# A change to a kernel

A Trainium2 kernel in raw Bass. Each change is traced through the code before it is run; then its result is given, and at the end why.

## The inputs

From the reference program:

~~~python
kernel_name = 'mk_gnn_preln_d2_gnn_r8_6b074a'
~~~

The reference program's inputs, by name, type and shape:

~~~text
x: float32 [1250, 512]
src: int32 [21250]
dst: int32 [21250]
edge_attr_128: float32 [21250, 128]
L0_gnn_Wl0: float32 [512, 512]
L0_gnn_bl0: float32 [512]
L0_gnn_Wr0: float32 [512, 512]
L0_gnn_Wl1: float32 [512, 512]
L0_gnn_bl1: float32 [512]
L0_gnn_Wr1: float32 [512, 512]
L1_gnn_W1: float32 [512, 640]
L1_gnn_b1: float32 [512]
L1_gnn_W2: float32 [512, 512]
L1_gnn_b2: float32 [512]
L1_gnn_W_ih: float32 [1536, 512]
L1_gnn_W_hh: float32 [1536, 512]
L1_gnn_b_ih: float32 [1536]
L1_gnn_b_hh: float32 [1536]
L1_gnn_gamma: float32 [512]
L1_gnn_beta: float32 [512]
L1_gnn_run_mean: float32 [512]
L1_gnn_run_var: float32 [512]
~~~

## The kernel

This version passes the check below. Parts that the changes do not touch are left out, as marked.

~~~python
import concourse.bass as bass
from concourse import mybir
from contextlib import ExitStack
P = 128
N = 1250
D = 512
ED = 128
E = 21250
NT = -(-N // P)
NP = NT * P
LAST = N - (NT - 1) * P
KC = D // P
ET = -(-E // P)
FULL = E // P
TAIL = E - FULL * P
U = 3
TC = 172
ROWS2 = ET - P
EPS = 1e-5
# ... lines 20 to 33 stand in the diff
EB = 4
MB = 3
JOBS = []
for _c in range(NT):
    if _c < 2 * KC:
# ... lines 39 to 69 left out
def build_gnn(nc, x, src, dst, edge_attr, Wl0, bl0, Wr0, Wl1, bl1, Wr1, W1, b1, W2, b2, W_ih, W_hh,
              b_ih, b_hh, gamma, beta, run_mean, run_var, out, p_table, h_stash, xh_stash):
    f32, f32r, f16, i32 = mybir.dt.float32, mybir.dt.float32r, mybir.dt.float16, mybir.dt.int32
    ALU, ACT, AX = mybir.AluOpType, mybir.ActivationFunctionType, mybir.AxisListType
    weight_rows = {"Wl0": Wl0, "Wr0": Wr0, "Wl1": Wl1, "Wr1": Wr1, "W1a": W1, "W2": W2}
    for g, gate in enumerate("rzn"):
        weight_rows["ih_" + gate] = W_ih[g * D:(g + 1) * D, :]
        weight_rows["hh_" + gate] = W_hh[g * D:(g + 1) * D, :]
    with ExitStack() as ctx:
        KB = 1024
        top = [nc.sbuf_base + (-nc.sbuf_base) % 32]
        def region(nbytes):
            at = top[0]
# ... lines 83 to 85 left out
        class Part:
            def __init__(self, start, nbytes):
                self.at, self.end = start, start + nbytes
# ... lines 89 to 97 left out
        def part(nbytes):
            return Part(region(nbytes), nbytes)
        misc = part(13 * KB + KB // 4)
        ident = misc("ident", [P, P], f32)
        iota = misc("iota", [P, P], f32)
# ... lines 103 to 109 stand in the diff
        mv = misc("mv", [P, NT, 2], f32)
        ln = misc("ln", [P, 6, NT], f32)
        rstd = misc("rstd", [P, NT], f32)
        shift = misc("shift", [P, NT], f32)
        w1b_at = misc.at
        W1b_hi = misc("W1b_hi", [P, D], f32r)
        W1b_lo = misc("W1b_lo", [P, D], f32r)
        W1b_done = Part(w1b_at, 4 * KB)
# ... lines 118 to 127 stand in the diff
        feat = part(40 * KB)
        feat_at = feat.at
        hT_hi = feat("hT_hi", [P, NT, D], f32r)
        hT_lo = feat("hT_lo", [P, NT, D], f32r)
        x1 = Part(feat_at, 20 * KB)("x1", [P, NT, D], f32)
# ... lines 133 to 140 left out
        AT = sage("AT", [P, NT, NP], f32)
# ... lines 142 to 152 left out
        rows = Part(big, 50 * KB)
        dst_i = rows("dst_i", [P, 2, P], i32)
        src_i = rows("src_i", [P, 2, P], i32)
        real_i = rows("real_i", [P, P], i32)
        dst_f = rows("dst_f", [P, 2, P], f32)
        src_f = rows("src_f", [P, 2, P], f32)
        real_f = rows("real_f", [P, P], f32)
        ends = rows("ends", [P, 4], f32)
# ... lines 161 to 168 stand in the diff
        chunk_lo = rows("chunk_lo", [16, 1], f32)
        chunk_hi = rows("chunk_hi", [16, 1], f32)
        reach = rows("reach", [16, 4], f32)
        line = rows("line", [1, 8, 32], f32)
        line_i = rows("line_i", [1, 2, 32], i32)
        def inside(at, nbytes):
            return Part(big + int(at * KB), int(nbytes * KB))
        before = inside(0, 20)
# ... lines 177 to 183 stand in the diff
        eaT_hi = [edge(f"eaT_hi{j}", [P, 4 * P], f32r) for j in range(2)]
# ... lines 185 to 193 stand in the diff
        RT_lo = inside(0, 20)("RT_lo", [P, KC, NP], f32r)
        RT_hi = inside(46, 20)("RT_hi", [P, KC, NP], f32r)
        in_ta = inside(20, 4)
        ta = [in_ta(f"ta{j}", [P, D], f32) for j in range(2)]
        gru = inside(24, 22)
# ... lines 199 to 207 left out
        gathered = [in_xs(f"gathered{j}", [P, 2 * D], f32) for j in range(GB)]
# ... lines 209 to 219 left out
        bias = part(10 * KB)
# ... lines 221 to 229 left out
        ps = ctx.enter_context(nc.psum_tensor("ps", [P, 8 * D], f32))
        bank = [ps[:, b * D:(b + 1) * D] for b in range(8)]
        psA = [ps[:, 0:3 * D], ps[:, 3 * D:6 * D]]
        psT = [bank[6], bank[7]]
        psQ = [ps[:, 0:2 * D], ps[:, 2 * D:4 * D]]
        names = """idx_zero idx_loaded x_loaded const ends_made tables ends_bcast tile_tables
            reach_made reach_T tab_ready tab2_ready hot_ready hot_used counts_done counts_out ln_stats ln_sqrt ln_ready
# ... lines 237 to 252 stand in the diff
        block = ctx.enter_context(nc.Block())
        class Visits:
            def __init__(self, eng):
                self.eng, self.base, self.at = eng, [], []
            def load(self, c):
                if not self.at:
                    self.at.append(self.eng.value_load(tab[0:1, 16:17], min_val=1, max_val=700))
                while len(self.base) <= c:
                    k = len(self.base)
                    self.base.append(self.eng.value_load(tab[0:1, k:k + 1], min_val=-U * 700, max_val=ET))
                    self.at.append(self.eng.value_load(tab[0:1, 17 + k:18 + k], min_val=2, max_val=700))
            def of(self, c):
                self.load(c)
                return self.base[c], self.at[c], self.at[c + 1]
# ... lines 267 to 283 stand in the diff
            for t, a in ((dst_i, dst), (src_i, src)):
                sp.dma_start(t[:, 0, :], a[0:P * P].rearrange("(t p) -> t p", p=P)).then_inc(S["idx_loaded"], 16)
                sp.dma_start(t[0:FULL - P, 1, :], a[P * P:FULL * P].rearrange("(t p) -> t p", p=P))\
                  .then_inc(S["idx_loaded"], 16)
            sp.dma_start(dst_i[FULL - P:FULL - P + 1, 1, P - TAIL:P], dst[FULL * P:E].unsqueeze(0))\
              .then_inc(S["idx_loaded"], 16)
            sp.dma_start(src_i[FULL - P:FULL - P + 1, 1, :], src[E - P:E].unsqueeze(0)).then_inc(S["idx_loaded"], 16)
            sp.dma_start(real_i[0:FULL - P, :], dst[P * P:FULL * P].rearrange("(t p) -> t p", p=P))\
              .then_inc(S["idx_loaded"], 16)
            sp.dma_start(real_i[FULL - P:FULL - P + 1, :], dst[E - P:E].unsqueeze(0)).then_inc(S["idx_loaded"], 16)
            def stage_weights(w):
                if STAGED.index(w):
                    sp.wait_ge(S["tr_pe"], LAST_JOB[STAGED[STAGED.index(w) - 1]] + 1)
                rows_of = weight_rows[w]
                sp.dma_start(stage[:, :, 0:rows_of.shape[1]], rows_of.rearrange("(b p) k -> p b k", p=P))\
                  .then_inc(S["staged"], 16)
            sp.wait_ge(S["idx_loaded"], 16 * 8)
            stage_weights("Wl0")
            sp.wait_ge(S["x_loaded"], 32)
            for t, a in ((bl0_b, bl0), (bl1_b, bl1), (b1_b, b1), (G_b, run_var), (B_b, beta),
                         (za[0], gamma), (za[1], run_mean)):
                sp.dma_start(t[:, :], a.partition_broadcast(P)).then_inc(S["bias_loaded"], 16)
# ... lines 306 to 309 left out
            stage_weights("W2")
            sp.wait_ge(S["x1_made"], NT)
            for t, a in ((br_b, b_ih[0:D]), (bz_b, b_ih[D:2 * D]), (za[0], b_hh[0:D]), (za[1], b_hh[D:2 * D])):
                sp.dma_start(t[:, :], a.partition_broadcast(P)).then_inc(S["gate_bias"], 16)
            stage_weights("hh_r")
# ... lines 315 to 338 stand in the diff
            for w in ("ih_n", "hh_n", "ih_z", "hh_z"):
                stage_weights(w)
            for n in range(NT):
                size = P if n < NT - 1 else LAST
                if n >= 2:
                    sp.wait_ge(S["z_diff"], n - 1)
                else:
                    sp.wait_ge(S["n_made"], NT - 1 + n)
                sp.dma_start(te[n % 2][:, :], h_stash[:, n, :]).then_inc(h_loaded[n % 2], 16)
                if n >= 2:
                    sp.wait_ge(S["z_out"], n - 1)
                sp.dma_start(tf[n % 2][:, :], xh_stash[:, n, :]).then_inc(xh_loaded[n % 2], 16)
                if n >= 1:
                    sp.wait_ge(S["z_out"], n)
                    sp.dma_start(out[(n - 1) * P:n * P, :], tc[(n - 1) % 2][:, :])\
                      .then_inc(out_stored[(n - 1) % 2], 16)
            sp.wait_ge(S["z_out"], NT)
            sp.dma_start(out[(NT - 1) * P:N, :], tc[(NT - 1) % 2][0:LAST, :]).then_inc(out_stored[(NT - 1) % 2], 16)
            for j in range(2):
                sp.wait_ge(out_stored[j], 16 * (NT // 2))
        @block.gpsimd
        def _(pool):
            chain = [0]
            def link(ins):
                chain[0] += 1
                ins.then_inc(S["pool_chain"], 1)
                pool.wait_ge(S["pool_chain"], chain[0])
# ... lines 366 to 368 left out
            link(pool.affine_select(out=ident[:, :], in_=ident[:, :], compare_op=ALU.not_equal, fill=1.0,
                                    base=0, pattern=[[-1, P]], channel_multiplier=1))
# ... lines 371 to 380 left out
            pool.iota(iota16[:, :], pattern=[[1, NP]], base=0, channel_multiplier=0,
                      allow_small_or_imprecise_dtypes=True)
            pool.iota(iota[:, :], pattern=[[1, P]], base=0, channel_multiplier=0,
                      allow_small_or_imprecise_dtypes=True)
            pool.iota(window[:, :], pattern=[[P, NW]], base=0, channel_multiplier=0,
# ... lines 386 to 393 stand in the diff
                pool.tensor_tensor(xt[:, n, :], x1[:, n, :], h2[:, n, :], ALU.add).then_inc(S["xh_made"], 1)
            pool.memset(Racc[:, :, :], 0.0).then_inc(S["racc_zero"], 1)
# ... lines 396 to 427 stand in the diff
                pool.wait_ge(S["n_hn"], n + 1)
                pool.tensor_tensor(ta[n % 2][:, :], ta[n % 2][:, :], rn[:, n, :], ALU.mult).then_inc(S["n_mul"], 1)
                pool.wait_ge(S["n_mul"], n + 1)
                pool.tensor_tensor(ta[n % 2][:, :], ta[n % 2][:, :], bin_b[:, :], ALU.add).then_inc(S["n_bias"], 1)
            for n in range(NT):
# ... lines 433 to 439 left out
                pool.tensor_tensor(tf[n % 2][:, :], tf[n % 2][:, :], B_b[:, :], ALU.add).then_inc(S["z_base"], 1)
        @block.scalar
        def _(act):
# ... lines 443 to 476 left out
            def make_h(c):
# ... lines 478 to 481 left out
                act.activation(ht[c % 2][:, :], xt[:, c, :], ACT.Relu, bias=shift[:, c:c + 1],
                               scale=rstd[:, c:c + 1]).then_inc(S["h_made"], 1)
# ... lines 484 to 486 left out
            for c in range(NT):
                visits.load(c)
                act.wait_ge(S["counts_done"], c + 1)
                counts = psA[c % 2][:, 0:NP].rearrange("p (s d) -> p s d", s=NT)
# ... lines 491 to 514 left out
            for n in range(NT):
# ... lines 516 to 520 left out
                act.activation(ht[n % 2][:, :], za[n % 2][:, :], ACT.Relu).then_inc(S["g_made"], 1)
# ... lines 522 to 543 left out
            act.wait_ge(S["sv_done"], 2 * NT)
            def make_h2(n):
                act.activation(h2[:, n, :], x1[:, n, :], ACT.Relu, bias=shift[:, n:n + 1],
                               scale=rstd[:, n:n + 1]).then_inc(S["h2_made"], 1)
# ... lines 548 to 556 stand in the diff
                act.activation(eaT_hi[q % 2][:, 0:w], psT[q % 2][:, 0:w], ACT.Copy).then_inc(S["ea_hi"], 1)
            def relu_messages(n):
# ... lines 559 to 575 stand in the diff
                if g >= 2:
                    act.wait_ge(S["R_T"], g - 1)
                act.activation(Rtmp[g % 2][:, :], bank[4], ACT.Copy).then_inc(S["R_out"], 1)
            make_h2(0)
# ... lines 580 to 592 left out
                act.dma_start(h_stash[:, n, :], h2[:, n, :]).then_inc(S["h_stored"], 16)
                if n >= 2:
                    store_p(n - 2)
            store_p(NT - 2)
# ... lines 597 to 627 stand in the diff
                act.activation(RT_hi[:, 2 * half:2 * half + 2, nb * D:nb * D + w],
                               Racc[:, 2 * half:2 * half + 2, nb * D:nb * D + w], ACT.Copy).then_inc(S["RT_hi"], 1)
            for i in range(3 * KC):
                nb, oc = i // KC, i % KC
                act.wait_ge(S["agg_f"], i + 1)
                act.wait_ge(S["agg_done"], KC * (nb + 1))
                w = min(D, NP - nb * D)
                act.activation(RT_hi[:, oc, nb * D:nb * D + w], ta[i % 2][:, 0:w], ACT.Copy).then_inc(S["agg_hi"], 1)
                if i == 3:
                    act.wait_ge(S["RT_lo"], 6)
# ... lines 638 to 661 left out
        def _(dve):
            chain = [0]
            def link(ins):
                chain[0] += 1
                ins.then_inc(S["dve_chain"], 1)
                dve.wait_ge(S["dve_chain"], chain[0])
# ... lines 668 to 700 left out
            dve.tensor_copy(srcF[:, :], psT[0][:, 256:256 + TC]).then_inc(S["tile_tables"], 1)
# ... lines 702 to 717 left out
            dve.scalar_tensor_tensor(tab[0:1, 0:NT], line[0:1, 4, 15:15 + NT], -float(U), line[0:1, 0, 0:NT],
                                     ALU.mult, ALU.add).then_inc(S["tab_ready"], 1)
            link(dve.tensor_scalar(base_b[:, :], gends[:, 0, :], float(BASE_MAX), None, ALU.min))
            link(dve.tensor_tensor(gends[:, 2, :], gends[:, 1, :], base_b[:, :], ALU.subtract))
# ... lines 722 to 739 stand in the diff
            def ln_finish(k):
                a, b = LN_CHUNKS[k]
                dve.wait_ge(S["ln_sqrt"], k + 1)
                link(dve.reciprocal(ln[:, 2, a:b], ln[:, 1, a:b]))
# ... lines 744 to 749 left out
            def lo_part(name, k):
# ... lines 751 to 759 left out
                dve.tensor_tensor(lo, i, hi.bitcast(f32), ALU.subtract).then_inc(S["tr_lo"], 1)
# ... lines 761 to 764 left out
            for c in range(NT):
                base, v0, v1 = visits.of(c)
# ... lines 767 to 842 left out
            for n in range(NT):
# ... lines 844 to 848 left out
                if n < NT - 1:
                    last = stats(n)
                if n < KC:
                    lo_part("W1a", n)
                if n == KC:
                    lo_part("W1b", 0)
                if n == NT - 3:
# ... lines 856 to 864 stand in the diff
                dve.tensor_tensor(eaT_lo[q % 2][:, 0:w], psT[q % 2][:, 0:w], eaT_hi[q % 2][:, 0:w].bitcast(f32),
# ... lines 866 to 887 stand in the diff
                dve.tensor_scalar(diag[c % 2][:, :], ident[:, :], cnt[:, c:c + 1], None, ALU.mult)\
                   .then_inc(S["diag_made"], 1)
            def cntb_copy(q):
                w = min(D, NP - q * D)
                dve.wait_ge(S["cntb_done"], min(NT, KC * (q + 1)))
                dve.tensor_copy(cntb[:, q * D:q * D + w], bank[(3, 4, 2)[q]][:, 0:w]).then_inc(S["cntb_out"], 1)
            lo_part("h2", 0)
            lo_part("h2", 1)
            dve.memset(ones_f[:, :], 1.0).then_inc(S["diag_made"], 1)
# ... lines 897 to 900 left out
            for n in range(NT):
# ... lines 902 to 910 left out
                dve.tensor_tensor(va[n % 2][:, :], bank[n % 2], b1_b[:, :], ALU.add).then_inc(S["p_made"], 1)
                if n == KC:
                    dve.wait_ge(S["gate_bias"], 64)
                    dve.tensor_tensor(br_b[:, :], br_b[:, :], za[0][:, :], ALU.add)
                    link(dve.tensor_tensor(bz_b[:, :], bz_b[:, :], za[1][:, :], ALU.add))
                    cntb_copy(0)
                if n == 2 * KC:
                    cntb_copy(1)
# ... lines 919 to 960 stand in the diff
                dve.wait_ge(S["RT_hi"], i + 1)
                dve.tensor_tensor(RT_lo[:, 2 * half:2 * half + 2, nb * D:nb * D + w],
                                  Racc[:, 2 * half:2 * half + 2, nb * D:nb * D + w],
                                  RT_hi[:, 2 * half:2 * half + 2, nb * D:nb * D + w].bitcast(f32), ALU.subtract)\
                   .then_inc(S["RT_lo"], 1)
            def agg_lo(i):
                nb, oc = i // KC, i % KC
                w = min(D, NP - nb * D)
                dve.wait_ge(S["agg_hi"], i + 1)
                dve.tensor_tensor(RT_lo[:, oc, nb * D:nb * D + w], ta[i % 2][:, 0:w],
                                  RT_hi[:, oc, nb * D:nb * D + w].bitcast(f32), ALU.subtract)\
                   .then_inc(S["agg_lo"], 1)
            for i in range(3 * KC):
                nb, oc = i // KC, i % KC
                w = min(D, NP - nb * D)
                dve.wait_ge(S["agg_done"], i + 1)
                if i >= 2:
                    dve.wait_ge(S["agg_lo"], i - 1)
                dve.scalar_tensor_tensor(ta[i % 2][:, 0:w], cntb[:, nb * D:nb * D + w], b2col[:, oc:oc + 1],
                                         bank[2 + i % 4][:, 0:w], ALU.mult, ALU.add).then_inc(S["agg_f"], 1)
# ... lines 981 to 1037 left out
        def _(pe):
# ... lines 1039 to 1041 left out
            for q, (lo, hi) in enumerate(((0, 2), (1, 3))):
                pe.matmul(psT[1][:, q * 256:q * 256 + P], ends_w[:, lo, :], ident[:, :], start=True, stop=True)
                last = pe.matmul(psT[1][:, q * 256 + P:q * 256 + ET], ends_w[0:ROWS2, hi, :],
                                 ident[0:ROWS2, 0:ROWS2], start=True, stop=True)
            last.then_inc(S["ends_bcast"], 1)
            for q, rows_f in enumerate((dst_f, src_f)):
                pe.transpose(psT[0][:, q * 256:q * 256 + P], rows_f[:, 0, :], ident[:, :])
                last = pe.transpose(psT[0][:, q * 256 + P:q * 256 + TC], rows_f[0:two, 1, :], ident[0:two, 0:two])
# ... lines 1050 to 1053 left out
            def job(name, k):
# ... lines 1055 to 1059 left out
                for b in range(KC):
# ... lines 1061 to 1068 left out
                    last = pe.transpose(psT[j % 2][:, b * P:(b + 1) * P], i, ident[:, :])
                last.then_inc(S["tr_pe"], 1)
            def product(o, lhs, rhs, start=True, stop=True):
                for kc in range(KC):
                    for p, (a, b) in enumerate(((0, 0), (0, 1), (1, 0))):
                        last = pe.matmul(o, lhs[a](kc), rhs[b](kc), start=start and kc == 0 and p == 0,
# ... lines 1075 to 1089 left out
            for c in range(NT):
                if c >= 2:
                    pe.wait_ge(S["counts_out"], c - 1)
                A = psA[c % 2]
                for q in range(3):
                    pe.matmul(A[:, q * D:(q + 1) * D], zeros16[:, 0:P], zeros16[:, :], start=True, stop=False)
                base, v0, v1 = visits.of(c)
# ... lines 1097 to 1104 left out
                for q in range(3):
                    last = pe.matmul(A[:, q * D:(q + 1) * D], zeros16[:, 0:P], zeros16[:, :], start=False, stop=True)
# ... lines 1107 to 1118 left out
            def product_sv(layer, n):
# ... lines 1120 to 1129 left out
                with pe.If(exact > 0):
                    for s in range(NT):
                        last = pe.matmul(o, AT[:, s, n * P:(n + 1) * P], u_all[:, s, :],
                                         start=s == 0, stop=s == NT - 1)
                    last.then_inc(S["sv_done"], 1)
                with pe.Else():
                    for s in range(NT):
                        pe.matmul(o, AT_r[:, s, n * P:(n + 1) * P], u_hi[:, s, :], start=s == 0, stop=False)
                        last = pe.matmul(o, AT_r[:, s, n * P:(n + 1) * P], u_lo[:, s, :],
# ... lines 1139 to 1167 left out
            def transpose_edges(q):
                pairs = range(2 * q, min(2 * q + 2, NPAIR))
                for n in pairs:
                    pe.wait_ge(ea_loaded[n % EB], 16 * (n // EB + 1))
# ... lines 1172 to 1178 stand in the diff
            def multiply_edges(n):
                q = n // 2
                hi, lo = (t[q % 2][:, n % 2 * 2 * P:(n % 2 + 1) * 2 * P] for t in (eaT_hi, eaT_lo))
# ... lines 1182 to 1188 stand in the diff
                    last = pe.matmul(o, lo[:, e], W1b_hi[:, :], start=False, stop=True)
# ... lines 1190 to 1211 stand in the diff
                if g:
                    pe.wait_ge(S["R_added"], g)
# ... lines 1214 to 1222 stand in the diff
            job_h2(0)
            for n in range(NT):
                if n + 1 < NT:
                    job_h2(n + 1)
# ... lines 1227 to 1229 left out
                if n >= 2:
                    pe.wait_ge(S["p_made"], n - 1)
                product(bank[n % 2], nodes(hT, n), weights("W1a")).then_inc(S["p_done"], 1)
                pe.wait_ge(S["diag_made"], n + 2)
                pe.matmul(bank[(3, 4, 2)[n // KC]][:, (n % KC) * P:(n % KC + 1) * P], ones_f[:, :],
                          diag[n % 2][:, :], start=True, stop=True).then_inc(S["cntb_done"], 1)
# ... lines 1236 to 1284 stand in the diff
                state_part(1, kc)
            w2 = slot[SLOT["W2"]]
            for i in range(3 * KC):
                nb, oc = i // KC, i % KC
                w = min(D, NP - nb * D)
                if i >= 4:
                    pe.wait_ge(S["agg_f"], i - 3)
                for kc in range(KC):
                    if oc == 0 and kc % 2 == 0:
                        pe.wait_ge(S["RT_lo"], 2 * nb + kc // 2 + 1)
                    for p, (a, b) in enumerate(((0, 0), (0, 1), (1, 0))):
                        last = pe.matmul(bank[2 + i % 4][:, 0:w], w2[a][:, kc, oc * P:(oc + 1) * P],
                                         RT[b][:, kc, nb * D:nb * D + w], start=kc == 0 and p == 0,
                                         stop=kc == KC - 1 and p == 2)
                last.then_inc(S["agg_done"], 1)
# ... lines 1300 to 1305 left out
            pe.wait_ge(S["tr_lo"], LAST_JOB["ih_r"] + 1)
            pe.wait_ge(S["agg_f"], 3 * KC)
            pe.wait_ge(S["agg_lo"], 3 * KC)
# ... lines 1309 to 1359 left out
    args.append(nc.dram_tensor("p_table", (NP, D), f32, kind="Internal").ap())
# ... lines 1361 to 1365 left out
~~~

## The check

Each version is built for the chip and then run in the instruction-level simulator with its race detector on. The run must end, and the outputs must be finite and agree with the reference within bounds. A version can fail by a data race, a semaphore race, a deadlock, NaN or inf, wrong values, a read of memory that it has not written, or a refusal by the build. The simulator fills memory that was never written with NaN and refuses most reads of bytes that still belong to an earlier tile. The race detector takes semaphore waits and drains, with what follows from them, as order. Queue order serves between TensorE's matmuls and transposes, except in the row-tile case below; on another engine it does not order a compute instruction's write after an earlier compute instruction's read, whatever the distance. It also counts as data races, when nothing orders them, two engines on one PSUM bank and 32-partition quadrant, reads included; two matmuls from different row tiles of one tiling mode into one bank and quadrant; and two Pool instructions in which different Q7 cores both read or both write the same 16 partitions, the cores being counted from each operand's start partition. A wait on an engine's compute instruction covers its earlier compute instructions. Most reads of SBUF or PSUM bytes last written under another tensor's name are refused, padding included.

## Change 1, to the kernel above

~~~diff
--- before.py
+++ after.py
@@ -20,14 +20,11 @@
 NG = 14
 GT = 12
 GP = GT // 2
-NPAIR = (ET - 1) // 2
+NPAIR = -(-ET // 2)
 NQUAD = -(-NPAIR // 2)
 PAIRS_OF = [min(GP, NPAIR - g * GP) for g in range(NG)]
-WHOLE = 2
-def whole(n):
-    return n % GP == WHOLE
-def parted(n):
-    return sum(not whole(i) for i in range(n))
+def tiles_of(n):
+    return min(2, ET - 2 * n)
 BASE_MAX = NP - P
 NW = 10
 GB = 5
@@ -103,7 +100,6 @@
         srcI = misc("srcI", [P, TC], i32)
         dstF = misc("dstF", [P, TC], f32)
         tab = misc("tab", [1, 32], i32)
-        ea_row = misc("ea_row", [1, TC], i32)
         cnt = misc("cnt", [P, NT], f32)
         rcnt = misc("rcnt", [P, NT], f32)
         bn6 = misc("bn6", [P, NT, 6], f32)
@@ -118,10 +114,9 @@
         bin_b = W1b_done("bin_b", [P, D], f32)
         bhn_b = W1b_done("bhn_b", [P, D], f32)
         b2col = misc("b2col", [P, KC], f32)
-        idx = misc("idx", [P, 1], i32)
         base_b = misc("base_b", [P, NG], f32)
         dstR = misc("dstR", [P, NG * GT], f32)
-        dstX = misc("dstX", [P, ET], f32)
+        keys = misc("keys", [P, NG * GT], f32)
         window = misc("window", [P, NW], f32)
         tab2 = misc("tab2", [1, 32], i32)
         sums = misc("sums", [P, 3, NT], f32)
@@ -161,8 +156,7 @@
         ends_w = rows("ends_w", [P, 4, P], f32)
         gends = rows("gends", [P, 4, NG], f32)
         gline = rows("gline", [P, 4], f32)
-        gkey = rows("gkey", [P, NG * GT], f32)
-        last_base = rows("last_base", [P, 1], f32)
+        from_b = rows("from_b", [P, NG], f32)
         span = rows("span", [16, 8, ET], f32)
         tile_no = rows("tile_no", [16, ET], f32)
         tile_up = rows("tile_up", [16, ET], f32)
@@ -177,7 +171,6 @@
         h2 = before("h2", [P, NT, D], f32)
         m_hi = [inside(8 * j, 4)(f"m_hi{j}", [P, 2 * D], f32r) for j in range(MB)]
         m_lo = [inside(8 * j + 4, 4)(f"m_lo{j}", [P, 2 * D], f32r) for j in range(MB)]
-        m_all = [inside(8 * j, 4)(f"m_all{j}", [P, 2 * D], f32) for j in range(MB)]
         Racc = inside(24, 22)("Racc", [P, KC, NP], f32)
         edge = inside(44, 26)
         ea = [edge(f"ea{j}", [P, 2, ED], f32) for j in range(EB)]
@@ -185,9 +178,6 @@
         eaT_lo = [edge(f"eaT_lo{j}", [P, 4 * P], f32r) for j in range(2)]
         hot = [edge(f"hot{j}", [P, 2 * P], f32r) for j in range(MB)]
         apart = edge("apart", [P, 2 * P], f32)
-        x_ea = edge("x_ea", [P, ED], f32)
-        x_eaT_hi = edge("x_eaT_hi", [P, P], f32r)
-        x_eaT_lo = edge("x_eaT_lo", [P, P], f32r)
         Rtmp = [edge(f"Rtmp{j}", [P, D], f32) for j in range(2)]
         ones_f = edge("ones_f", [P, P], f32)
         diag = [edge(f"diag{j}", [P, P], f32) for j in range(2)]
@@ -237,16 +227,17 @@
             h_made staged tr_pe tr_hi tr_lo u_done u_out sv_done z_made g_made x1_made
             h2_made p_done p_made xh_made h_stored xh_stored bias_loaded bias_sqrt
             u_lo u_whole sums_made
-            ea_T ea_hi ea_lo q_done q_used m_hi m_lo apart_made hot_made summed racc_zero
-            R_out R_T R_added RT_hi RT_lo diag_made cntb_done cntb_out agg_done agg_f agg_hi agg_lo
-            x_ea x_idx x_gathered x_T x_hi x_lo x_q x_add x_m_hi x_m_lo x_hot x_summed x_R_out x_R_T x_R_added x_over
+            racc_zero again R_all RT_hi RT_lo diag_made cntb_done cntb_out agg_done agg_f agg_hi agg_lo
             r_done r_sum r_made n_done n_hn n_mul n_bias n_sum n_made z_done z_sum z_gate z_diff z_mul
-            z_base z_out dve_chain pool_chain gate gate_bias n_bias_loaded""".split()
+            z_base z_out dve_chain pool_chain gate_bias n_bias_loaded""".split()
         S = {n: ctx.enter_context(nc.semaphore("s_" + n)) for n in names}
+        of_edges = "keys_made ea_T ea_hi ea_lo q_done q_used m_hi m_lo apart_made hot_made summed R_out R_T R_added".split()
+        S.update((n, ctx.enter_context(nc.semaphore("s_" + n))) for n in of_edges)
+        ea_loaded = [ctx.enter_context(nc.semaphore(f"s_ea_loaded{j}")) for j in range(EB)]
+        p_gathered = [ctx.enter_context(nc.semaphore(f"s_p_gathered{j}")) for j in range(GB)]
         x_again = [ctx.enter_context(nc.semaphore(f"s_x_again{j}")) for j in range(2)]
         p_stored = [ctx.enter_context(nc.semaphore(f"s_p_stored{j}")) for j in range(2)]
-        ea_loaded = [ctx.enter_context(nc.semaphore(f"s_ea_loaded{j}")) for j in range(EB)]
-        p_gathered = [ctx.enter_context(nc.semaphore(f"s_p_gathered{j}")) for j in range(GB)]
+        edge_range = range(S[of_edges[0]].num, p_gathered[GB - 1].num + 1)
         h_loaded = [ctx.enter_context(nc.semaphore(f"s_h_loaded{j}")) for j in range(2)]
         xh_loaded = [ctx.enter_context(nc.semaphore(f"s_xh_loaded{j}")) for j in range(2)]
         out_stored = [ctx.enter_context(nc.semaphore(f"s_out_stored{j}")) for j in range(2)]
@@ -267,17 +258,9 @@
         def first_tile(eng, v, base):
             return nc.s_assert_within(eng.snap(v * U + base), 0, TC - U,
                                       skip_runtime_bounds_check_because="the tile tables bound the visits")
-        class Rest:
-            def __init__(self, eng):
-                self.eng = eng
-                eng.wait_ge(S["tab2_ready"], 1)
-                self.windows = eng.value_load(tab2[0:1, 0:1], min_val=1, max_val=NW)
-                self.tiles = eng.value_load(tab2[0:1, 1:2], min_val=1, max_val=ET)
-            def tile(self, i):
-                return nc.s_assert_within(self.eng.snap(i * -1 + (ET - 1)), 0, ET - 1,
-                                          skip_runtime_bounds_check_because="the loop counts the tiles")
-        XM, XG = MB - 1, GB - 1
-        XT, XQ, XR = bank[5], bank[2], bank[3]
+        def passes(eng):
+            eng.wait_ge(S["tab2_ready"], 1)
+            return eng.value_load(tab2[0:1, 0:1], min_val=1, max_val=NW)
         @block.sync
         def _(sp):
             sp.wait_ge(S["idx_zero"], 2)
@@ -315,24 +298,16 @@
             for n in range(NT):
                 sp.wait_ge(S["xh_made"], n + 1)
                 sp.dma_start(xh_stash[:, n, :], xt[:, n, :]).then_inc(S["xh_stored"], 16)
-            def load_edges(n):
-                sp.dma_start(ea[n % EB][:, :, :], edge_attr[2 * n * P:2 * (n + 1) * P, :].rearrange("(j p) k -> p j k", p=P))\
-                  .then_inc(ea_loaded[n % EB], 16)
-            for n in range(EB):
-                load_edges(n)
-            rest = Rest(sp)
-            with sp.Fori(0, rest.windows) as w:
-                with sp.Fori(0, rest.tiles) as i:
-                    t = rest.tile(i)
-                    row = sp.value_load(ea_row[0:1, bass.ds(t, 1)], min_val=0, max_val=E - P)
-                    sp.wait_ge(S["x_T"], w * ET + i + 1)
-                    sp.sem_inc(S["gate"], 1)
-                    sp.dma_start(x_ea[:, :], edge_attr[bass.ds(row, P), :]).then_inc(S["x_ea"], 16)
-            for n in range(EB, NPAIR):
-                sp.wait_ge(S["ea_T"], (n - EB) // 2 + 1)
-                load_edges(n)
-                if n == EB + 1:
-                    stage_weights("ih_r")
+            with sp.Fori(0, passes(sp)) as w:
+                sp.wait_ge(S["again"], w + 1)
+                for n in range(NPAIR):
+                    if n >= EB:
+                        sp.wait_ge(S["ea_T"], (n - EB) // 2 + 1)
+                    j = tiles_of(n)
+                    e = min(2 * n * P, E - j * P)
+                    sp.dma_start(ea[n % EB][:, 0:j, :], edge_attr[e:e + j * P, :].rearrange("(j p) k -> p j k", p=P))\
+                      .then_inc(ea_loaded[n % EB], 16)
+            stage_weights("ih_r")
             sp.wait_ge(S["RT_lo"], 6)
             for t, a in ((bin_b, b_ih[2 * D:3 * D]), (bhn_b, b_hh[2 * D:3 * D])):
                 sp.dma_start(t[:, :], a.partition_broadcast(P)).then_inc(S["n_bias_loaded"], 16)
@@ -386,8 +361,6 @@
                       allow_small_or_imprecise_dtypes=True)
             pool.memset(ones16[:, :], 1.0)
             pool.memset(zeros16[:, :], 0.0).then_inc(S["const"], 1)
-            link(pool.iota(ea_row[:, :], pattern=[[P, TC]], base=0, channel_multiplier=0))
-            link(pool.tensor_scalar(ea_row[:, :], ea_row[:, :], E - P, None, ALU.min))
             for n in range(NT):
                 pool.wait_ge(S["h2_made"], n + 1)
                 pool.wait_ge(S["x1_made"], n + 1)
@@ -396,32 +369,20 @@
             pool.wait_ge(S["xh_stored"], 16 * NT)
             pool.wait_ge(p_stored[0], 16 * (NT // 2))
             pool.wait_ge(p_stored[1], 16 * (NT // 2))
-            rest = Rest(pool)
-            with pool.Fori(0, rest.windows) as w:
-                with pool.Fori(0, rest.tiles) as i:
-                    v = w * ET + i
-                    pool.wait_ge(S["x_summed"], v + 1)
-                    pool.sem_inc(S["gate"], 1)
-                    t = rest.tile(i)
-                    pool.tensor_copy(idx[:, :], srcI[:, bass.ds(t, 1)]).then_inc(S["x_idx"], 1)
-                    pool.wait_ge(S["x_idx"], v + 1)
-                    pool.sem_inc(S["gate"], 1)
-                    pool.indirect_dma_start(
-                        out=gathered[XG][:, 0:D], out_offset=None, in_=p_table[:, :],
-                        in_offset=bass.IndirectOffsetOnAxis(ap=idx[:, 0:1], axis=0)).then_inc(S["x_gathered"], 16)
-            for n in range(NPAIR):
-                b = n % GB
-                if n == XG:
-                    pool.wait_ge(S["x_over"], 1)
-                if n >= GB and whole(n - GB):
-                    pool.wait_ge(S["m_hi"], n - GB + 1)
-                elif n >= GB:
-                    pool.wait_ge(S["m_lo"], parted(n - GB + 1))
-                for j in range(2):
-                    pool.indirect_dma_start(
-                        out=gathered[b][:, j * D:(j + 1) * D], out_offset=None, in_=p_table[:, :],
-                        in_offset=bass.IndirectOffsetOnAxis(ap=srcI[:, 2 * n + j:2 * n + j + 1], axis=0))\
-                        .then_inc(p_gathered[b], 16)
+            pool.sem_inc(S["again"], 1)
+            with pool.Fori(0, passes(pool)) as w:
+                for n in range(NPAIR):
+                    b = n % GB
+                    if n >= GB:
+                        pool.wait_ge(S["m_lo"], n - GB + 1)
+                    for j in range(tiles_of(n)):
+                        pool.indirect_dma_start(
+                            out=gathered[b][:, j * D:(j + 1) * D], out_offset=None, in_=p_table[:, :],
+                            in_offset=bass.IndirectOffsetOnAxis(ap=srcI[:, 2 * n + j:2 * n + j + 1], axis=0))\
+                            .then_inc(p_gathered[b], 16)
+                pool.wait_ge(S["R_all"], w + 1)
+                pool.sem_clear(edge_range)
+                pool.sem_inc(S["again"], 1)
             pool.wait_ge(S["xh_stored"], 16 * NT)
             pool.wait_ge(S["n_bias_loaded"], 32)
             for n in range(NT):
@@ -548,9 +509,8 @@
             def store_p(n):
                 act.wait_ge(S["p_made"], n + 1)
                 act.dma_start(p_table[n * P:(n + 1) * P, :], va[n % 2][:, :]).then_inc(p_stored[n % 2], 16)
-            act.wait_ge(S["tab2_ready"], 1)
             def hi_of_edges(q):
-                w = P * min(4, 2 * (NPAIR - 2 * q))
+                w = P * min(4, ET - 4 * q)
                 act.wait_ge(S["ea_T"], q + 1)
                 if q >= 2:
                     act.wait_ge(S["q_done"], 2 * q - 2)
@@ -559,17 +519,18 @@
                 act.wait_ge(S["q_used"], n + 1)
                 if n >= MB:
                     act.wait_ge(S["summed"], n - MB + 1)
-                o = (m_all if whole(n) else m_hi)[n % MB]
-                act.activation(o[:, :], gathered[n % GB][:, :], ACT.Relu).then_inc(S["m_hi"], 1)
+                w = D * tiles_of(n)
+                act.activation(m_hi[n % MB][:, 0:w], gathered[n % GB][:, 0:w], ACT.Relu).then_inc(S["m_hi"], 1)
             def distances(n):
                 if n:
                     act.wait_ge(S["hot_made"], n)
-                for j in range(2):
+                for j in range(tiles_of(n)):
                     act.activation(apart[:, j * P:(j + 1) * P], iota[:, :], ACT.Abs,
                                    bias=dstR[:, 2 * n + j:2 * n + j + 1], scale=-1.0).then_inc(S["apart_made"], 1)
             def one_hot(n):
-                act.wait_ge(S["apart_made"], 2 * (n + 1))
-                act.activation(hot[n % MB][:, :], apart[:, :], ACT.Relu, bias=1.0, scale=-1.0)\
+                act.wait_ge(S["apart_made"], min(2 * (n + 1), ET))
+                w = P * tiles_of(n)
+                act.activation(hot[n % MB][:, 0:w], apart[:, 0:w], ACT.Relu, bias=1.0, scale=-1.0)\
                    .then_inc(S["hot_made"], 1)
             def take_window(g):
                 act.wait_ge(S["summed"], min(GP * (g + 1), NPAIR))
@@ -597,31 +558,23 @@
             store_p(NT - 1)
             for n in range(KC):
                 hi_part("hh_r", n)
-            hi_of_edges(0)
-            hi_of_edges(1)
             act.wait_ge(S["h_stored"], 16 * NT)
-            rest = Rest(act)
-            with act.Fori(0, rest.windows) as w:
-                with act.Fori(0, rest.tiles) as i:
-                    v = w * ET + i
-                    act.wait_ge(S["x_T"], v + 2)
-                    act.activation(x_eaT_hi[:, :], XT[:, 0:P], ACT.Copy).then_inc(S["x_hi"], 1)
-                    act.wait_ge(S["x_add"], v + 1)
-                    act.activation(m_hi[XM][:, 0:D], gathered[XG][:, 0:D], ACT.Relu).then_inc(S["x_m_hi"], 1)
-                    act.wait_ge(S["x_summed"], v + 2)
-                    act.activation(Rtmp[1][:, :], XR, ACT.Copy).then_inc(S["x_R_out"], 1)
-            for n in range(NPAIR):
-                if n >= GP + 2 and (n - 2) % GP == 0:
-                    take_window((n - 2) // GP - 1)
-                if n % 2 and (n + 3) // 2 < NQUAD:
-                    hi_of_edges((n + 3) // 2)
-                if n == 0:
-                    act.wait_ge(S["x_over"], 1)
-                distances(n)
-                relu_messages(n)
-                one_hot(n)
-            take_window(NG - 1)
-            act.wait_ge(S["R_added"], NG)
+            windows = passes(act)
+            with act.Fori(0, windows) as w:
+                act.wait_ge(S["again"], w + 1)
+                hi_of_edges(0)
+                hi_of_edges(1)
+                act.wait_ge(S["keys_made"], 1)
+                for n in range(NPAIR):
+                    if n >= GP + 2 and (n - 2) % GP == 0:
+                        take_window((n - 2) // GP - 1)
+                    if n % 2 and (n + 3) // 2 < NQUAD:
+                        hi_of_edges((n + 3) // 2)
+                    distances(n)
+                    relu_messages(n)
+                    one_hot(n)
+                take_window(NG - 1)
+            act.wait_ge(S["R_all"], windows)
             for i in range(6):
                 nb, half = i // 2, i % 2
                 w = min(D, NP - nb * D)
@@ -722,18 +675,13 @@
             link(dve.tensor_reduce(gline[:, 0:1], gends[:, 2, :], AX.X, ALU.max))
             link(dve.tensor_scalar(gline[:, 1:2], gline[:, 0:1], float(P - 1), None, ALU.is_le))
             dve.tensor_scalar(tab2[0:1, 0:1], gline[0:1, 1:2], float(1 - NW), float(NW), ALU.mult, ALU.add)
-            dve.tensor_scalar(tab2[0:1, 1:2], gline[0:1, 1:2], float(1 - ET), float(ET), ALU.mult, ALU.add)
-            dve.tensor_copy(tab2[0:1, 2:2 + NG], base_b[0:1, :])
-            link(dve.tensor_tensor(last_base[:, :], base_b[:, NG - 1:NG], gline[:, 1:2], ALU.mult))
+            link(dve.tensor_scalar(from_b[:, :], base_b[:, :], gline[:, 1:2], None, ALU.mult))
+            dve.tensor_copy(tab2[0:1, 2:2 + NG], from_b[0:1, :])
             dve.wait_ge(S["const"], 2)
-            dve.tensor_copy(tab2[0:1, 16:16 + NW], window[0:1, :])
-            link(dve.tensor_tensor(gkey[:, :].rearrange("p (g t) -> p g t", t=GT),
-                                   dstF[:, 0:NG * GT].rearrange("p (g t) -> p g t", t=GT),
-                                   base_b[:, :].unsqueeze(2).to_broadcast([P, NG, GT]), ALU.subtract))
-            dve.tensor_copy(tab2[0:1, 16:17], last_base[0:1, :])
-            dve.tensor_scalar(dstX[:, :], dstF[:, 0:ET], last_base[:, 0:1], None, ALU.subtract)
-            link(dve.tensor_scalar(dstR[:, :], gkey[:, :], 1.0, gline[:, 1:2], ALU.add, ALU.mult))
-            dve.tensor_scalar(dstR[:, :], dstR[:, :], 1.0, None, ALU.subtract).then_inc(S["tab2_ready"], 1)
+            dve.tensor_tensor(keys[:, :].rearrange("p (g t) -> p g t", t=GT),
+                              dstF[:, 0:NG * GT].rearrange("p (g t) -> p g t", t=GT),
+                              from_b[:, :].unsqueeze(2).to_broadcast([P, NG, GT]), ALU.subtract)\
+               .then_inc(S["tab2_ready"], 1)
             def ln_begin(k):
                 a, b = LN_CHUNKS[k]
                 dve.tensor_scalar(ln[:, 0, a:b], mv[:, a:b, 1], EPS, None, ALU.add).then_inc(S["ln_stats"], 1)
@@ -856,9 +804,8 @@
                     link(last)
                     ln_begin(1)
                     ln_finish(1)
-            dve.wait_ge(S["tab2_ready"], 1)
             def lo_of_edges(q):
-                w = P * min(4, 2 * (NPAIR - 2 * q))
+                w = P * min(4, ET - 4 * q)
                 dve.wait_ge(S["ea_hi"], q + 1)
                 if q >= 2:
                     dve.wait_ge(S["q_done"], 2 * q - 2)
@@ -866,22 +813,28 @@
                                   ALU.subtract).then_inc(S["ea_lo"], 1)
             def add_gathered(n):
                 dve.wait_ge(S["q_done"], n + 1)
-                dve.wait_ge(p_gathered[n % GB], 32 * (n // GB + 1))
-                dve.tensor_tensor(gathered[n % GB][:, :], psQ[n % 2], gathered[n % GB][:, :], ALU.add)\
+                dve.wait_ge(p_gathered[n % GB], 32 * (n // GB) + 16 * tiles_of(n))
+                w = D * tiles_of(n)
+                dve.tensor_tensor(gathered[n % GB][:, 0:w], psQ[n % 2][:, 0:w], gathered[n % GB][:, 0:w], ALU.add)\
                    .then_inc(S["q_used"], 1)
             def lo_of_messages(n):
                 dve.wait_ge(S["m_hi"], n + 1)
                 if n >= MB:
                     dve.wait_ge(S["summed"], n - MB + 1)
-                dve.scalar_tensor_tensor(m_lo[n % MB][:, :], gathered[n % GB][:, :], 0.0, m_hi[n % MB][:, :].bitcast(f32),
+                w = D * tiles_of(n)
+                dve.scalar_tensor_tensor(m_lo[n % MB][:, 0:w], gathered[n % GB][:, 0:w], 0.0,
+                                         m_hi[n % MB][:, 0:w].bitcast(f32),
                                          ALU.max, ALU.subtract).then_inc(S["m_lo"], 1)
-            def add_window(g):
+            def add_window(g, w):
                 base = dve.value_load(tab2[0:1, 2 + g:3 + g], min_val=0, max_val=BASE_MAX)
+                base = nc.s_assert_within(dve.snap(base + w * P), 0, BASE_MAX,
+                                          skip_runtime_bounds_check_because="either is zero")
                 dve.wait_ge(S["R_T"], g + 1)
                 if g:
                     dve.wait_ge(S["R_added"], g)
                 o = Racc[:, :, bass.ds(base, P)]
-                dve.tensor_tensor(o, bank[5].rearrange("p (k n) -> p k n", k=KC), o, ALU.add).then_inc(S["R_added"], 1)
+                dve.tensor_tensor(o, bank[5].rearrange("p (k n) -> p k n", k=KC), o, ALU.add)\
+                   .then_inc(S["R_added" if g < NG - 1 else "R_all"], 1)
             def diagonal(c):
                 if c >= 2:
                     dve.wait_ge(S["cntb_done"], c - 1)
@@ -919,42 +872,24 @@
             cntb_copy(2)
             for k in range(KC):
                 lo_part("hh_r", k)
-            lo_of_edges(0)
-            lo_of_edges(1)
-            rest = Rest(dve)
+            windows = passes(dve)
             dve.wait_ge(S["racc_zero"], 1)
-            with dve.Fori(0, rest.windows) as w:
-                at = dve.value_load(tab2[0:1, bass.ds(dve.snap(w + 16), 1)], min_val=0, max_val=BASE_MAX)
-                with dve.Fori(0, rest.tiles) as i:
-                    v = w * ET + i
-                    t = rest.tile(i)
-                    dve.tensor_scalar(hot[XM][:, 0:P], iota[:, :], window[:, bass.ds(w, 1)], dstX[:, bass.ds(t, 1)],
-                                      ALU.add, ALU.is_equal).then_inc(S["x_hot"], 1)
-                    dve.wait_ge(S["x_hi"], v + 1)
-                    dve.tensor_tensor(x_eaT_lo[:, :], XT[:, 0:P], x_eaT_hi[:, :].bitcast(f32),
-                                      ALU.subtract).then_inc(S["x_lo"], 1)
-                    dve.wait_ge(S["x_q"], v + 1)
-                    dve.wait_ge(S["x_gathered"], v * 16 + 16)
-                    dve.tensor_tensor(gathered[XG][:, 0:D], XQ, gathered[XG][:, 0:D], ALU.add).then_inc(S["x_add"], 1)
-                    dve.wait_ge(S["x_m_hi"], v + 1)
-                    dve.scalar_tensor_tensor(m_lo[XM][:, 0:D], gathered[XG][:, 0:D], 0.0, m_hi[XM][:, 0:D].bitcast(f32),
-                                             ALU.max, ALU.subtract).then_inc(S["x_m_lo"], 1)
-                    dve.wait_ge(S["x_R_T"], v + 1)
-                    o = Racc[:, :, bass.ds(at, P)]
-                    dve.tensor_tensor(o, XR.rearrange("p (k n) -> p k n", k=KC), o, ALU.add)\
-                       .then_inc(S["x_R_added"], 1)
-                    dve.wait_ge(S["x_R_added"], v + 2)
-            dve.drain().then_inc(S["x_over"], 1)
-            for n in range(NPAIR):
-                add_gathered(n)
-                if n and not whole(n - 1):
-                    lo_of_messages(n - 1)
-                if n % 2 and (n + 3) // 2 < NQUAD:
-                    lo_of_edges((n + 3) // 2)
-                if n >= GP + 2 and (n - 2) % GP == 0:
-                    add_window((n - 2) // GP - 1)
-            lo_of_messages(NPAIR - 1)
-            add_window(NG - 1)
+            with dve.Fori(0, windows) as w:
+                dve.wait_ge(S["again"], w + 1)
+                dve.tensor_scalar(dstR[:, :], keys[:, :], window[:, bass.ds(w, 1)], None, ALU.subtract)\
+                   .then_inc(S["keys_made"], 1)
+                lo_of_edges(0)
+                lo_of_edges(1)
+                for n in range(NPAIR):
+                    add_gathered(n)
+                    if n:
+                        lo_of_messages(n - 1)
+                    if n % 2 and (n + 3) // 2 < NQUAD:
+                        lo_of_edges((n + 3) // 2)
+                    if n >= GP + 2 and (n - 2) % GP == 0:
+                        add_window((n - 2) // GP - 1, w)
+                lo_of_messages(NPAIR - 1)
+                add_window(NG - 1, w)
             for i in range(6):
                 nb, half = i // 2, i % 2
                 w = min(D, NP - nb * D)
@@ -1172,7 +1107,7 @@
                 if q >= 2:
                     pe.wait_ge(S["ea_lo"], q - 1)
                 for n in pairs:
-                    for j in range(2):
+                    for j in range(tiles_of(n)):
                         k = 2 * (n % 2) + j
                         last = pe.transpose(psT[q % 2][:, k * P:(k + 1) * P], ea[n % EB][:, j, :], ident[:, :])
                 last.then_inc(S["ea_T"], 1)
@@ -1182,7 +1117,7 @@
                 pe.wait_ge(S["ea_lo"], q + 1)
                 if n >= 2:
                     pe.wait_ge(S["q_used"], n - 1)
-                for j in range(2):
+                for j in range(tiles_of(n)):
                     o, e = psQ[n % 2][:, j * D:(j + 1) * D], slice(j * P, (j + 1) * P)
                     pe.matmul(o, hi[:, e], W1b_hi[:, :], start=True, stop=False)
                     pe.matmul(o, hi[:, e], W1b_lo[:, :], start=False, stop=False)
@@ -1190,22 +1125,15 @@
                 last.then_inc(S["q_done"], 1)
             def sum_messages(n):
                 g, i = n // GP, n % GP
-                if whole(n):
-                    pe.wait_ge(S["m_hi"], n + 1)
-                else:
-                    pe.wait_ge(S["m_lo"], parted(n + 1))
+                pe.wait_ge(S["m_lo"], n + 1)
                 pe.wait_ge(S["hot_made"], n + 1)
                 if i == 0 and g:
                     pe.wait_ge(S["R_out"], g)
-                for j in range(2):
+                for j in range(tiles_of(n)):
                     h = hot[n % MB][:, j * P:(j + 1) * P]
-                    if whole(n):
-                        last = pe.matmul(bank[4], h.bitcast(f32), m_all[n % MB][:, j * D:(j + 1) * D],
-                                         start=False, stop=False)
-                        continue
                     pe.matmul(bank[4], h, m_hi[n % MB][:, j * D:(j + 1) * D], start=i == 0 and j == 0, stop=False)
                     last = pe.matmul(bank[4], h, m_lo[n % MB][:, j * D:(j + 1) * D],
-                                     start=False, stop=i == PAIRS_OF[g] - 1 and j == 1)
+                                     start=False, stop=i == PAIRS_OF[g] - 1 and j == tiles_of(n) - 1)
                 last.then_inc(S["summed"], 1)
             def turn_window(g):
                 pe.wait_ge(S["R_out"], g + 1)
@@ -1214,9 +1142,6 @@
                 for b in range(KC):
                     last = pe.transpose(bank[5][:, b * P:(b + 1) * P], Rtmp[g % 2][:, b * P:(b + 1) * P], ident[:, :])
                 last.then_inc(S["R_T"], 1)
-            pe.sem_inc(S["x_T"], 1)
-            pe.sem_inc(S["x_summed"], 1)
-            pe.sem_inc(S["x_R_added"], 1)
             def job_h2(n):
                 pe.wait_ge(S["h2_made"], n + 1)
                 job("h2", n)
@@ -1236,49 +1161,32 @@
             for k in range(KC):
                 job("hh_r", k)
             pe.wait_ge(S["tr_lo"], LAST_JOB["hh_r"] + 1)
-            transpose_edges(0)
-            transpose_edges(1)
-            pe.wait_ge(S["p_made"], NT)
-            pe.wait_ge(S["cntb_out"], 3)
-            multiply_edges(0)
-            rest = Rest(pe)
-            with pe.Fori(0, rest.windows) as w:
-                with pe.Fori(0, rest.tiles) as i:
-                    v = w * ET + i
-                    pe.wait_ge(S["x_ea"], v * 16 + 16)
-                    pe.transpose(XT[:, 0:P], x_ea[:, :], ident[:, :]).then_inc(S["x_T"], 1)
-                    pe.wait_ge(S["x_lo"], v + 1)
-                    pe.matmul(XQ, x_eaT_hi[:, :], W1b_hi[:, :], start=True, stop=False)
-                    pe.matmul(XQ, x_eaT_hi[:, :], W1b_lo[:, :], start=False, stop=False)
-                    pe.matmul(XQ, x_eaT_lo[:, :], W1b_hi[:, :], start=False, stop=True).then_inc(S["x_q"], 1)
-                    pe.wait_ge(S["x_m_lo"], v + 1)
-                    pe.wait_ge(S["x_R_added"], v + 1)
-                    pe.matmul(XR, hot[XM][:, 0:P], m_hi[XM][:, 0:D], start=True, stop=False)
-                    pe.matmul(XR, hot[XM][:, 0:P], m_lo[XM][:, 0:D], start=False, stop=True).then_inc(S["x_summed"], 1)
-                    pe.wait_ge(S["x_R_out"], v + 1)
-                    for b in range(KC):
-                        last = pe.transpose(XR[:, b * P:(b + 1) * P], Rtmp[1][:, b * P:(b + 1) * P], ident[:, :])
-                    last.then_inc(S["x_R_T"], 1)
-            pe.wait_ge(S["x_over"], 1)
-            for n in range(NPAIR):
-                if n % 2 and (n + 3) // 2 < NQUAD:
-                    transpose_edges((n + 3) // 2)
-                if n + 1 < NPAIR:
-                    multiply_edges(n + 1)
-                if n >= GP + 2 and (n - 2) % GP == 0:
-                    turn_window((n - 2) // GP - 1)
-                if n >= 2:
-                    sum_messages(n - 2)
-            sum_messages(NPAIR - 2)
-            sum_messages(NPAIR - 1)
             def state_part(n, kc):
                 for p, (a, b) in enumerate(((0, 0), (0, 1), (1, 0))):
                     pe.matmul(bank[n % 2], nodes(hT, n)[a](kc), weights("hh_r")[b](kc),
                               start=kc == 0 and p == 0, stop=False)
-            pe.wait_ge(S["q_used"], NPAIR)
+            pe.wait_ge(S["p_made"], NT)
+            pe.wait_ge(S["cntb_out"], 3)
             pe.wait_ge(S["tr_lo"], LAST_JOB["hh_r"] + 1)
-            state_part(0, 0)
-            turn_window(NG - 1)
+            with pe.Fori(0, passes(pe)) as w:
+                pe.wait_ge(S["again"], w + 1)
+                transpose_edges(0)
+                transpose_edges(1)
+                multiply_edges(0)
+                for n in range(NPAIR):
+                    if n % 2 and (n + 3) // 2 < NQUAD:
+                        transpose_edges((n + 3) // 2)
+                    if n + 1 < NPAIR:
+                        multiply_edges(n + 1)
+                    if n >= GP + 2 and (n - 2) % GP == 0:
+                        turn_window((n - 2) // GP - 1)
+                    if n >= 2:
+                        sum_messages(n - 2)
+                sum_messages(NPAIR - 2)
+                sum_messages(NPAIR - 1)
+                pe.wait_ge(S["q_used"], NPAIR)
+                state_part(0, 0)
+                turn_window(NG - 1)
             for kc in range(1, KC):
                 state_part(0, kc)
             for kc in range(KC):
~~~

### Trace

1. Diff, in order.
 - Constants: `NPAIR = -(-ET // 2)`; `whole`/`parted` go; `tiles_of(n)` is new.
 - misc: `ea_row`, `idx`, `dstX` go; `keys` [P,168] is new. rows: `from_b` replaces `gkey`, `last_base`. `m_all` and `x_*` go.
 - Semaphores: `again`, `R_all`, and a block from `keys_made` to `p_gathered[4]` named by `edge_range`. `Rest` becomes `passes`.
 - SP, Pool, ACT, DVE and PE each wrap the unrolled edge pipeline in `Fori(0, passes)`. Pool clears `edge_range` at the end of every pass. `stage_weights("ih_r")` moves after SP's loop.
 - DVE tables: `keys` is made once and `dstR` once per pass. `add_window` adds `w * P`.
 - PE: `state_part(0, 0)` and `turn_window(NG - 1)` are inside the loop.

2. Constants. E/P gives FULL=166, TAIL=2, ET=167. NPAIR=84, NQUAD=42, and 14 groups of 6 pairs make 84, so PAIRS_OF[13]=6. `tiles_of(83)`=1, otherwise 2.

3. Tail tile. At n=83, j=1 and e=min(21248, 21122)=21122, so rows E-128..E-1 are loaded. That matches `src[E - P:E]` and the `dst_i` row filled only at its last TAIL entries. The fill of the other entries is left out; the earlier version treated tile 166 through the same dst and src rows, so the layout agrees. Quad 41 holds pairs 82 and 83, three transposes; `w = P * min(4, 167-164)` = 3P on both ACT and DVE. `ea[3][:, 1, :]` is stale in that visit but is not read.

4. Space. misc loses 688+4+668 bytes and gains 672. rows loses 672+4 and gains 56. The edge part only shrinks. Nothing grows.

5. Table values. `from_b = base_b * flag`. Flag 1: one pass, window[0]=0, keys = dst - base, and `add_window` uses base. Flag 0: ten passes, from_b=0, dstR = dst - 128w, target column 0+128w, at most 1152 = BASE_MAX. Both branches hit the right columns, each edge once. Is anything read before its write? `from_b` is linked before `tensor_copy` and `keys`. `window` is behind `const`. The increment sits on the `keys` instruction, whose wait covers the earlier tab2 writes, and `passes` waits for it on every engine, DVE included. Column 167 of `dstF` was read over the same 0:NG*GT range before; its writer is unseen.

6. Does group 13's base cover tile 166? The old code subtracted `base_b[:, NG - 1:NG]` from it in the one-window case, so that base was already meant for it. The lines that form gends are left out.

7. Counts in one pass.
 - `p_gathered` at n=83: slot 3, n//5=16, wait 512+16. Earlier visits 3, 8, ..., 78 are sixteen times 32=512, plus one gather=528.
 - `apart_made`: 83*2+1=167=min(168,167).
 - `stop` at n=83: i=5, j=0=tiles_of-1.
 - `ea_loaded` at n=83: 16*21, and slot 3 is visited 21 times.
 - `R_added` gets 13 increments (g=0..12). The largest waits are g=13 on PE and DVE, both 13. The last add goes to `R_all`.

8. Progress. SP load 4 waits ea_T>=1, given by transpose_edges(0). PE n=1 transposes quad 2, needing ea_lo>=1, and DVE did lo_of_edges(0) first. ACT n=8 take_window(0) waits summed>=6, set at PE n=7 (sum 5). PE n=8 turn_window(0) needs R_out 1, and ACT gets there needing q_used 8 (multiply 7 at PE n=6), summed 5 and ea_T 6 (quad 5, transposed at PE n=7). DVE n=8 needs q_done 9, from PE n=7, then R_T 1. The same spacing holds at n=80 for g=12. At the end, PE sums 82 and 83, waits q_used 84, which DVE's last add_gathered gives, then turns window 13 after ACT's take_window. No cycle.

9. Could the clear overtake a wait or an increment? Pool waits `R_all` w+1, posted by DVE's add_window(13) after R_T 14.
 - Behind R_T 14: PE waits R_out 14 and R_added 13. Behind R_out 14: ACT waits summed 84 and R_T 12.
 - Full values consumed: ea_T 42 by ACT, ea_hi 42 by DVE, ea_lo 42 by PE (q+1), q_done 84 by DVE, q_used 84 by ACT and PE, m_hi 84 by DVE, m_lo 84 and hot_made 84 by PE, apart_made 167 and keys_made 1 by ACT, every ea_loaded by PE, every p_gathered by DVE.
 - SP's last wait, ea_T 40, precedes the load of pair 83, which PE awaits.
 So every increment and wait on a cleared semaphore precedes the clear. `again` and `R_all` lie outside the range, the five gather semaphores end it, and `x_again` is allocated after. The range relies on numbers given in sequence.

10. Next pass. SP, ACT, DVE and PE wait `again` w+1; Pool posts 1 before the loop and one more after each clear. Pool does not wait itself, but the gathers of its first five pairs follow R_all, behind all reads of `gathered`. Does DVE's `dstR` rewrite race with ACT's reads? ACT's distances precede R_out 14, hence R_all, hence `again`. The next pass's window 0 reads other columns of Racc than the last add wrote, and is also behind `again`. Banks 4, 5 and psT are covered the same way.

11. Bank 0. state_part(0,0) opens a group in each pass; the next pass's multiply_edges(0) starts bank 0 with start=True on the same in-order engine. The final pass leaves kc=0 there, and `for kc in range(1, KC)` accumulates on it. DVE's reads ended, by q_used 84.

12. Removed waits. `x_over` guarded buffers the x loop shared; that loop is gone. Entry to pass 0: p_table is complete by p_stored before `again`; ACT waits h_stored before overwriting the h2 bytes; `again` also follows xh_stored; PE waits p_made NT and cntb_out 3 before psQ; DVE waits racc_zero. `whole(n-GB)` waits become m_lo, which follows m_hi.

13. After the loop. ACT waits R_all `windows` before RT_hi overwrites edge bytes; RT_lo comes behind RT_hi. PE's agg matmul waits RT_lo, so bank 5's DVE read is past. stage "ih_r" waits for hh_r's transposes and needs nothing from the loop's consumers; printed PE uses come later. Printed lines show no later wait on a cleared semaphore.

14. Operands. `window[:, bass.ds(w, 1)]` was already a scalar with this loop bound. The Racc slice is asserted within 0..1152. 14 extra snaps in DVE's loop cost registers; the total cannot be formed.

15. Weighing. The riskiest new action is `pool.sem_clear(edge_range)` against waits of four engines. `pool.wait_ge(S["R_all"], w + 1)` closes it, with `again` guarding re-entry. No fault was found; what remains is unseen lines and builder limits. The forecast is a pass.

Verdict before the run: it passes the check (chance of passing: 84 in 100).

### Result

The version failed with a semaphore race.

~~~text
SemaphoreRace: Pool (I-10463) drains, which waits for semaphore $195  to reach 512, the software DGE's count for the DMAs it queued on it, but the semaphore is at 0 after being decremented or cleared without a dma_reset: on hardware Pool is still waiting (dma_reset the semaphore before clearing it).
~~~

## Trying a fix

The message says that Pool's drain waits for semaphore $195 to reach 512, the software DGE's count of DMAs queued on it, while the semaphore is at 0 after a clear. Slot 4 of p_gathered serves n = 4, 9, ..., 79: 16 visits of two gathers, 16 x 32 = 512, while slots 0 to 2 reach 544 and slot 3 reaches 528. So $195 is likely p_gathered[4]. The change ends each pass with pool.sem_clear(edge_range), which zeroes the five gather semaphores but leaves the DGE's counts standing. Ordering by R_all does not mend that. A dma_reset of the range has to precede the clear, after R_all shows every gather landed. One line there covers all five slots; no other printed line clears semaphores.

~~~diff
--- before.py
+++ after.py
@@ -382,4 +382,5 @@
                             .then_inc(p_gathered[b], 16)
                 pool.wait_ge(S["R_all"], w + 1)
+                pool.dma_reset(edge_range)
                 pool.sem_clear(edge_range)
                 pool.sem_inc(S["again"], 1)
~~~

R_all follows DVE's last wait on every gather slot, so no gather is in flight when dma_reset drops the old counts. The clear then leaves both count and semaphore at zero, and the next pass starts afresh. No space total or wait count changes. The remaining risk is the form dma_reset takes, an ordering rule between it and the clear, or a second fault behind the first; the message's own advice makes a pass the likelier outcome. Chance of passing: 77 in 100.

The patched version passed the check.

The run confirms that a `dma_reset` of the range in front of the clear removes the message, and that the rest of the check then passes; the patched version was not run on a chip. The patch cures the fault and gives up no part of the change. `edge_range` also holds engine semaphores and `ea_loaded`, so the reset names more than the five gather semaphores. No run tested a narrower reset. No other printed line needs the same repair.

## Why change 1 failed

The rule that decides the case comes from the message: a semaphore on which the software DGE has queued DMAs needs a `dma_reset` before it is cleared when a Pool drain after the clear waits for the software DGE's count on it. Before the change nothing printed cleared one. `p_gathered` was counted through a single pass, and the looped gathers ran on without a clear, with DVE waiting on `x_gathered` for `v * 16 + 16`.

The message says Pool on hardware would still be waiting. The Trainium skill (DMA: Bandwidth & Descriptors) asks for a dedicated semaphore, zero at first DMA use and waited on in multiples of 16. Harm on a chip from the clear rests on the message alone.

The trace in hindsight. Step 9 went wrong. It asked whether the clear overtakes an increment or a wait, and closed when DVE had consumed the last `p_gathered` values. That order holds, but it assumed that only the kernel's printed waits use a semaphore's value. The same step noted that "the five gather semaphores end it", yet the range was never split by who posts: engine instructions, SP's DMAs on `ea_loaded`, Pool's indirect DMAs on `p_gathered`. Step 13 repeated the gap with "no later wait on a cleared semaphore". Step 15 named the clear as the riskiest action but closed it with `R_all`.

The printed code showed `pool.indirect_dma_start(...)` with `.then_inc(p_gathered[b], 16)` and a range ending at `p_gathered[GB - 1].num + 1`, with no `dma_reset`. Step 7's counts hold. The patched version keeps the same waits and the same clear and passes with only the reset added, so `R_all` was enough order for the check; what was missing was the reset of the software DGE's own count.

To carry over. When a change clears a range of semaphores, sort the range by what posts each one. A semaphore posted by Pool's software DGE DMAs must not be cleared without a `dma_reset` when a Pool drain after the clear waits for the software DGE's count on it, even when every printed wait on it has passed.
